# A change to a kernel

A Trainium2 kernel in raw Bass. Each change is traced through the code before it is run; then its result is given, and at the end why.

## The inputs

The reference program's inputs, by name, type and shape:

~~~text
x: float32 [16, 512, 256]
ctx_1024: float32 [16, 1601, 256]
g_xattn: float32 [1]
g_ffn: float32 [1]
L0_xattn_Wq: float32 [256, 256]
L0_xattn_Wk: float32 [256, 256]
L0_xattn_Wv: float32 [256, 256]
L0_xattn_Wo: float32 [256, 256]
L0_xattn_bo: float32 [256]
L0_ffn_gate_w: float32 [8, 256]
L0_ffn_w_gate: float32 [8, 1024, 256]
L0_ffn_w_up: float32 [8, 1024, 256]
L0_ffn_w_down: float32 [8, 256, 1024]
~~~

## The kernel

This version passes the check below. Parts that the changes do not touch are left out, as marked.

~~~python
from contextlib import ExitStack
import concourse.bass as bass
from concourse import mybir
ALU = mybir.AluOpType
ACT = mybir.ActivationFunctionType
AX = mybir.AxisListType
F32 = mybir.dt.float32
BF16 = mybir.dt.bfloat16
U32 = mybir.dt.uint32
P = 128
BATCH = 16
T = 512
D = 256
HEADS = 16
HD = D // HEADS
NT = T // P
NH2 = D // P
GROUPS = 4
GH = HEADS // GROUPS
EXPERTS = 8
SLOTS = T // EXPERTS * 2
INNER = 1024
EPS = 1e-5
NEG = -1e30
PRODUCTS = [(c, rw, rs) for c in range(NH2) for rw, rs in ((0, 0), (0, 1), (1, 0))]
STACK = 6 * HD
ROWS = STACK + 2
MAX_UNITS = [(0, 0, 4), (1, 0, 2), (1, 2, 2)] + [(i, h, 1) for i in (2, 3) for h in range(GH)]
NMAX = len(MAX_UNITS)
# ... lines 30 to 33 left out
SC_BANK = [0, 1, 2, 0, 1, 2, 0, 1, 2, 1]
SC_BEFORE = [6 - NSC, 9 - NSC, 8 - NSC, 0, 1, 2, 3, 4, 5, 7]
PWIDTH = [T - P * j for j in range(NT)]
POFF = [0, 512, 1024, 896]
PALL = sum(PWIDTH)
def starts_job(p):
# ... lines 40 to 46 stand in the diff
            4: [("o", b - 2, 0, 0), ("o", b - 2, 0, 1), ("o+", b - 2, 0), ("ln1+", b + 1, 1)],
            5: [("o", b - 2, 1, 0), ("o", b - 2, 1, 1), ("o+", b - 2, 1)],
            7: [("tx", b + 1, 0), ("tx+", b + 1, 0)], 9: [("tx", b + 1, 1), ("tx+", b + 1, 1)]},
        1: {0: [("stack", b, 2)], 1: [("mt", b, 0), ("mt+", b, 0), ("yt", b - 1, 1)],
            2: [("mrow", b, 0), ("yt+", b - 1, 1)],
# ... lines 52 to 60 left out
        3: {0: [("kstore", b + 1)], 1: [("mt", b, 2), ("mt+", b, 2), ("yt", b - 1, 3)],
            2: [("mrow", b, 2), ("yt+", b - 1, 3)], 3: [("ll", b - 2), ("ll+", b - 2)],
            4: [("v", b + 1, 0, 0), ("v", b + 1, 0, 1), ("v+", b + 1, 0)], 5: [("lt", b - 2), ("lt+", b - 2)],
            6: [("v", b + 1, 1, 0), ("v", b + 1, 1, 1), ("v+", b + 1, 1), ("stack", b + 1, 0)], 7: [("ln1", b + 2, 0)],
            8: [("save", b - 2)], 9: [("ln1", b + 2, 1)], 10: [("stack", b + 1, 1)]},
    }
    for g in range(GROUPS):
        sc = (b, g - 2) if g >= 2 else (b - 1, g + 2)
        pv = (b, g - 3) if g >= 3 else (b - 1, g + 1)
        for k in range(NMAX):
            order.append(("max", b, g, k))
# ... lines 72 to 92 left out
def flamingo(nc, x, ctx_kv, g_xattn, g_ffn, wq, wk, wv, wo, bo, gate_w, w_gate, w_up, w_down, out):
    with ExitStack() as stack:
        def sem(name):
            return stack.enter_context(nc.semaphore(name))
        def sb(ctx, name, shape, dt):
            return ctx.enter_context(nc.sbuf_tensor(name, shape, dt))
        bank = [stack.enter_context(nc.psum_tensor(f"bank{i}", [P, 512], F32)) for i in range(8)]
        max_bank, sc_bank, pv_bank, job_bank = bank[0:2], bank[2:5], bank[5], bank[6:8]
# ... lines 101 to 103 left out
        tok_dram = nc.dram_tensor("tokens", [BATCH * T, 2 * D], BF16, kind="Internal").ap()
        ident = sb(stack, "ident", [P, P], F32)
        identb = sb(stack, "identb", [P, P], BF16)
        aff = sb(stack, "aff", [P, NT, EXPERTS * BATCH], F32)
        tanh_g = sb(stack, "tanh_g", [P, 2], F32)
        passed = {n: sem(f"passed_{n}") for n in ("dve", "pool", "sp")}
        with ExitStack() as ctx:
            attention(nc, ctx, stack, sb, sem, locals())
        with ExitStack() as ctx:
            experts(nc, ctx, sb, sem, locals())
def attention(nc, ctx, stack, sb, sem, g):
    x, ctx_kv, out = g["x"], g["ctx_kv"], g["out"]
    ident, identb, aff, tanh_g, passed = g["ident"], g["identb"], g["aff"], g["tanh_g"], g["passed"]
    max_bank, sc_bank, pv_bank, job_bank = g["max_bank"], g["sc_bank"], g["pv_bank"], g["job_bank"]
    q_dram, k_dram, m_dram, tok_dram = g["q_dram"], g["k_dram"], g["m_dram"], g["tok_dram"]
    mask_qk = sb(ctx, "mask_qk", [P, P], BF16)
    mask_kq = sb(ctx, "mask_kq", [P, P], BF16)
    wT = {n: sb(ctx, f"{n}T", [P, 2, NH2, D], BF16) for n in ("wq", "wk", "wv", "wo")}
    gwT = sb(ctx, "gwT", [P, NH2, 32], F32)
    llT = sb(ctx, "llT", [P, P], F32)
    bias = sb(ctx, "bias", [P, D], F32)
    minus_half = sb(ctx, "minus_half", [P, NT], F32)
# ... lines 126 to 130 left out
    cT = sb(ctx, "cT", [P, 2, NH2, T], BF16)
    parts = {"q": sb(ctx, "q_sb", [P, 3, NH2, T], BF16), "k": sb(ctx, "k_sb", [P, 3, NH2, T], BF16)}
    rest = sb(ctx, "rest", [P, 2, T], F32)
    qs = sb(ctx, "qs", [ROWS, GROUPS, GH, T], BF16)
    ks = sb(ctx, "ks", [ROWS, GROUPS, GH, T], BF16)
    prob = sb(ctx, "prob", [P, 2, GH, PALL], F32)
    v_new = sb(ctx, "v_new", [P, NT, D], F32)
    v_aug = sb(ctx, "v_aug", [P, NT, HEADS, 32], F32)
    mx = sb(ctx, "mx", [P, 2, GH, NT], F32)
    m_parts = sb(ctx, "m_sb", [GH * NT, 2, P], BF16)
    yT = sb(ctx, "yT", [P, T], F32)
    rden = sb(ctx, "rden", [P, NT, GH, 1], F32)
    yq = sb(ctx, "yq", [P, NT, D], F32)
    ynT = sb(ctx, "ynT", [P, 2, NH2, T], BF16)
    x1 = sb(ctx, "x1", [P, NT, D], F32)
    xn2 = sb(ctx, "xn2", [P, NT, D], F32)
    tok = sb(ctx, "tok", [P, NT, 2 * D], BF16)
    xn2T = sb(ctx, "xn2T", [P, NH2, T], F32)
    stats = {n: sb(ctx, f"{n}_stats", [P, NT, 6], F32) for n in ("ln1", "ln2")}
    mean_var = {n: sb(ctx, f"{n}_mv", [P, NT, 2], F32) for n in ("ln1", "ln2")}
    var_eps = {n: sb(ctx, f"{n}_ve", [P, NT], F32) for n in ("ln1", "ln2")}
    rstd = {n: sb(ctx, f"{n}_rstd", [P, NT], F32) for n in ("ln1", "ln2")}
    lmax = sb(ctx, "lmax", [P, NT, 1], F32)
    logit = sb(ctx, "logit", [P, NT, EXPERTS], F32)
# ... lines 155 to 245 stand in the diff
    stored = {n: sem(f"{n}_stored") for n in ("q", "k")}
    mrow_stored, x1_stored, tok_stored = sem("mrow_stored"), sem("x1_stored"), sem("tok_stored")
    filled = {n: sem(f"{n}_filled") for n in JOBS_A_BATCH}
    read = {n: sem(f"{n}_read") for n in JOBS_A_BATCH}
    hi_done = {n: sem(f"{n}_hi_done") for n in ("q", "k", "mt", "tx", "tc", "yb")}
    rest_split = sem("rest_split")
    max_filled, max_read = sem("max_filled"), sem("max_read")
    sc_filled, exp_done = sem("sc_filled"), sem("exp_done")
    pv_filled, pv_read = sem("pv_filled"), sem("pv_read")
    rden_done, vaug_done, res_done = sem("rden_done"), sem("vaug_done"), sem("res_done")
    ln_stats = {n: sem(f"{n}_stats_done") for n in ("ln1", "ln2")}
    ln_aggr = {n: sem(f"{n}_aggr_done") for n in ("ln1", "ln2")}
    ln_var = {n: sem(f"{n}_var_done") for n in ("ln1", "ln2")}
    ln_rstd = {n: sem(f"{n}_rstd_done") for n in ("ln1", "ln2")}
    ln_done = {n: sem(f"{n}_done") for n in ("ln1", "ln2")}
    tok_hi, tok_lo = sem("tok_hi"), sem("tok_lo")
    lmax_done, lexp_done, lsum_done, lrec_done, aff_done = (
        sem(n) for n in ("lmax_done", "lexp_done", "lsum_done", "lrec_done", "aff_done"))
# ... lines 264 to 280 left out
            q = [q for q in steps(b - 1) if starts_job(q) and JOB_BANK[key(q)] == mine]
            if not q:
                return
            q = q[-1]
        wait(pe, read[q[0]], count(q[1], JOBS_A_BATCH[q[0]], key(q)[1] + 1))
    with nc.Block() as block:
        @block.sync
        def _(sp):
            def hold(s, value):
                wait_apart(sp, s, value, passed["sp"])
            def load(b):
                hold(ln_done["ln1"], count(b, NT, 0))
                sp.dma_start(x_t[:, :, :], x[b].rearrange("(i p) d -> p i d", p=P)).then_inc(x_loaded, 16)
                hold(filled["tc"], count(b, NH2, 0))
                sp.dma_start(ctx_t[:, :, :], ctx_kv[b][0:T, :].rearrange("(i p) d -> p i d", p=P)).then_inc(ctx_loaded, 16)
            def piece(body, p):
# ... lines 297 to 299 left out
                elif kind == "res":
                    hold(read["o"], count(b, 2, 0))
                    sp.dma_start(res_t[:, :, :], x[b].rearrange("(i p) d -> p i d", p=P)).then_inc(res_loaded, 16)
                elif kind in ("qstore", "kstore"):
# ... lines 304 to 306 left out
                    for r in range(3):
                        for t in range(NH2):
                            sp.dma_start(dram[2 * t:2 * t + 2, r, :, :], parts[n][:, r, t, :]).then_inc(stored[n], 16)
                elif kind == "stack":
# ... lines 311 to 315 left out
                    for r in (3, 2, 1):
                        src = q_dram[b][gr][0:r].rearrange("r (d h) t -> (r d) (h t)", h=GH)
                        sp.dma_start(qs[at:at + r * HD, gr, :, :].rearrange("p h t -> p (h t)"), src)\
                            .then_inc(stack_loaded[gr], 16)
                        src = k_dram[b][gr][3 - r:4 - r].rearrange("r (d h) t -> r d (h t)", h=GH)
                        src = src.broadcast_to([r, HD, GH * T])
                        sp.dma_start(ks[at:at + r * HD, gr, :, :].rearrange("p h t -> p (h t)"), src)\
                            .then_inc(stack_loaded[gr], 16)
                        at += r * HD
                elif kind == "mrow":
# ... lines 326 to 328 left out
                    sp.dma_start(m_dram[b][gr].rearrange("r a q -> a r q"), m_parts[:, :, :]).then_inc(mrow_stored, 16)
                    hold(mrow_stored, n * 16 + 16)
                    hold(sc_filled, count(b, GROUPS * NSC, (gr + 1 - GROUPS) * NSC))
                    sp.dma_start(qs[STACK:ROWS, gr, :, :], m_dram[b][gr].rearrange("r (h i) q -> r h (i q)", h=GH))\
                        .then_inc(mrow_loaded[gr], 16)
                elif kind == "save":
                    hold(ln_stats["ln2"], count(b, NT, NT))
                    sp.dma_start(out[b].rearrange("(i p) d -> p i d", p=P), x1[:, :, :]).then_inc(x1_stored, 16)
                    hold(tok_lo, count(b, 1, 1))
                    if isinstance(b, int):
                        dst = tok_dram[b * T:(b + 1) * T, :]
# ... lines 340 to 351 stand in the diff
                    free_bank(pe, body, p)
                if key(p) in JOB_BANK:
                    to = job_bank[JOB_BANK[key(p)]]
                if kind == "max":
                    gr, k = p[2], p[3]
# ... lines 357 to 362 left out
                    dst = max_bank[(gr * NMAX + k) % 2]
                    for h in range(nh):
                        nc.tensor.matmul(dst[:, h * w:(h + 1) * w], qs[0:STACK, gr, h0 + h, i * P:(i + 1) * P],
                                         ks[0:STACK, gr, h0 + h, 0:w], start=True, stop=False)
                        last = nc.tensor.matmul(dst[:, h * w + w - P:(h + 1) * w], identb[:, :], mask_qk[:, :],
                                                start=False, stop=True)
                    last.then_inc(max_filled, 1)
                elif kind == "sc":
# ... lines 371 to 376 left out
                    for h in range(nh):
                        for j in tiles:
                            dst = sc_bank[SC_BANK[k]]
                            nc.tensor.matmul(dst[:, at:at + PWIDTH[j]], ks[:, gr, h0 + h, j * P:(j + 1) * P],
                                             qs[:, gr, h0 + h, j * P:T], start=True, stop=False)
                            last = nc.tensor.matmul(dst[:, at:at + P], identb[:, :], mask_kq[:, :],
                                                    start=False, stop=True)
                            at += PWIDTH[j]
                    last.then_inc(sc_filled, 1)
                elif kind == "pv":
# ... lines 387 to 392 left out
                    for h in range(GH):
                        last = nc.tensor.matmul(pv_bank[32 * h:32 * h + 32, j * P:T], v_aug[:, j, gr * GH + h, :],
                                                prob[:, gr % 2, h, POFF[j]:POFF[j] + PWIDTH[j]],
                                                start=(j == 0), stop=(j == NT - 1))
                    if j == NT - 1:
                        last.then_inc(pv_filled, 1)
                elif kind == "mt":
                    gr = p[2]
                    wait(pe, max_read, count(b, GROUPS * NMAX, (gr + 1) * NMAX))
                    nc.tensor.transpose(to[0:GH * NT, 0:P], mx[:, gr % 2, :, :].rearrange("p h i -> p (h i)"),
                                        ident[:, :]).then_inc(filled[kind], 1)
                elif kind == "yt":
                    wait(pe, pv_read, count(b, GROUPS, p[2] + 1))
                    for i in range(NT):
                        last = nc.tensor.transpose(to[:, i * P:(i + 1) * P], yT[:, i * P:(i + 1) * P], ident[:, :])
                    last.then_inc(filled[kind], 1)
                elif kind in ("yb", "tx", "tc", "xt"):
# ... lines 410 to 413 left out
                    elif kind == "tx":
                        wait(pe, ln_done["ln1"], count(b, NT, NT))
# ... lines 416 to 419 left out
                    for i in range(NT):
                        last = nc.tensor.transpose(to[:, i * P:(i + 1) * P], src[:, i, half * P:(half + 1) * P],
                                                   ident[:, :])
                    last.then_inc(filled[kind], 1)
                elif kind in ("q", "k"):
# ... lines 425 to 428 left out
                    for n in range(3 * p[3], 3 * p[3] + 3):
                        c, rw, rs = PRODUCTS[n]
                        last = nc.tensor.matmul(to[:, :], wT["w" + kind][:, rw, c, t * P:(t + 1) * P],
                                                src[:, rs, c, :], start=(n == 0), stop=(n == len(PRODUCTS) - 1))
                    if p[3] == 1:
                        last.then_inc(filled[kind], 1)
                elif kind in ("v", "o"):
# ... lines 436 to 439 left out
                    for n, (c, rw, rs) in enumerate(PRODUCTS):
                        last = nc.tensor.matmul(to[:, i2 * D:(i2 + 1) * D], src[:, rs, c, i * P:(i + 1) * P],
                                                wT["w" + kind][:, rw, c, :], start=(n == 0),
                                                stop=(n == len(PRODUCTS) - 1))
                    if p[3] == 1:
                        last.then_inc(filled[kind], 1)
                elif kind == "ll":
                    wait(pe, read["xt"], count(b, 2, 2))
                    for c in range(NH2):
                        for i in range(NT):
                            last = nc.tensor.matmul(to[32 * i:32 * i + 32, 0:P], gwT[:, c, :],
                                                    xn2T[:, c, i * P:(i + 1) * P],
                                                    start=(c == 0), stop=(c == NH2 - 1))
                    last.then_inc(filled[kind], 1)
                elif kind == "lt":
                    wait(pe, read["ll"], count(b, 1, 1))
                    nc.tensor.transpose(to[:, 0:P], llT[:, :], ident[:, :]).then_inc(filled[kind], 1)
# ... lines 457 to 462 stand in the diff
                if job and (job, key(p)[1]) in JOB_BANK:
                    src = job_bank[JOB_BANK[(job, key(p)[1])]]
                if kind == "sc":
                    gr, k = p[2], p[3]
# ... lines 467 to 475 left out
                elif kind == "pv+":
# ... lines 477 to 479 left out
                    nc.scalar.activation(yT[:, :], pv_bank[:, :], ACT.Copy).then_inc(pv_read, 1)
                elif kind == "mt+":
# ... lines 482 to 484 left out
                    nc.scalar.activation(m_parts[:, 0, :], src[0:GH * NT, 0:P], ACT.Copy, scale=-1.0)\
                        .then_inc(hi_done["mt"], 1)
                elif kind in ("tx+", "tc+", "yb+", "xt+"):
                    half = p[2]
                    dst, user, per = {"tx": (xT, "q", 2), "tc": (cT, "v", 2), "yb": (ynT, "o", 2),
# ... lines 490 to 492 left out
                    if job == "xt":
                        nc.scalar.activation(dst[:, half, :], src[:, :], ACT.Copy).then_inc(read[job], 1)
                    else:
                        nc.scalar.activation(dst[:, 0, half, :], src[:, :], ACT.Copy).then_inc(hi_done[job], 1)
                elif kind in ("q+", "k+"):
# ... lines 498 to 500 left out
                    nc.scalar.activation(parts[job][:, 0, t, :], src[:, :], ACT.Copy).then_inc(hi_done[job], 1)
                elif kind == "v+":
                    wait(act, filled["v"], count(b, 2, p[2] + 1))
                    wait(act, vaug_done, count(b, 1, 0))
                    nc.scalar.activation(v_new[:, 2 * p[2]:2 * p[2] + 2, :],
                                         src[:, :].rearrange("p (i d) -> p i d", i=2), ACT.Copy).then_inc(read["v"], 1)
                elif kind == "ll+":
                    wait(act, filled["ll"], count(b, 1, 1))
                    wait(act, filled["lt"], count(b, 1, 0))
                    nc.scalar.activation(llT[:, :], src[:, 0:P], ACT.Copy).then_inc(read["ll"], 1)
                elif kind == "lt+":
                    wait(act, read["lt"], count(b, 1, 1))
                    wait(act, aff_done, count(b, 1, 0))
                    nc.scalar.activation(lexp[:, :, :], logit[:, :, :], ACT.Exp).then_inc(lexp_done, 1)
            rounds(act, piece)
        @block.vector
        def _(dve):
            def norm_stats(n, src, b, half):
                for i in (2 * half, 2 * half + 1):
                    nc.vector.bn_stats(stats[n][:, i, :], src[:, i, :]).then_inc(ln_stats[n], 1)
                if half == 0:
                    return
                wait_apart(dve, ln_stats[n], count(b, NT, NT), passed["dve"])
                for i in range(NT):
                    nc.vector.bn_aggr(mean_var[n][:, i, :], stats[n][:, i, :]).then_inc(ln_aggr[n], 1)
# ... lines 526 to 528 left out
            def norm_apply(n, dst, src, b, half):
                wait(dve, ln_rstd[n], count(b, 1, 1))
                for i in (2 * half, 2 * half + 1):
                    nc.vector.tensor_scalar(dst[:, i, :], src[:, i, :], mean_var[n][:, i, 0:1],
                                            rstd[n][:, i:i + 1], ALU.subtract, ALU.mult).then_inc(ln_done[n], 1)
            def piece(body, p):
                kind, b = p[0], p[1]
                job = kind[:-1] if kind.endswith("+") else None
                if job and (job, key(p)[1]) in JOB_BANK:
                    src = job_bank[JOB_BANK[(job, key(p)[1])]]
# ... lines 539 to 547 left out
                elif kind == "mt+":
                    wait(dve, hi_done["mt"], count(b, GROUPS, p[2] + 1))
                    nc.vector.scalar_tensor_tensor(m_parts[:, 1, :], src[0:GH * NT, 0:P], -1.0, m_parts[:, 0, :],
                                                   ALU.mult, ALU.subtract).then_inc(read["mt"], 1)
                elif kind in ("tx+", "tc+", "yb+"):
                    half = p[2]
                    dst = {"tx": xT, "tc": cT, "yb": ynT}[job]
# ... lines 555 to 576 left out
                elif kind == "o+":
# ... lines 578 to 583 left out
                    nc.vector.scalar_tensor_tensor(
                        x1[:, 2 * t:2 * t + 2, :], src[:, :].rearrange("p (i d) -> p i d", i=2), tanh_g[:, 0:1],
                        res_t[:, 2 * t:2 * t + 2, :], ALU.mult, ALU.add).then_inc(read["o"], 1)
# ... lines 587 to 599 left out
                elif kind == "vaug":
                    wait(dve, pv_filled, count(b, GROUPS, 0))
                    wait(dve, read["v"], count(b, 2, 2))
                    nc.vector.tensor_copy(v_aug[:, :, :, 0:HD],
                                          v_new[:, :, :].rearrange("p i (h d) -> p i h d", h=HEADS))\
                        .then_inc(vaug_done, 1)
                elif kind == "lt+":
                    wait(dve, filled["lt"], count(b, 1, 1))
                    view = src[:, 0:P].rearrange("p (i e) -> p i e", i=NT)[:, :, 0:EXPERTS]
# ... lines 609 to 611 left out
                    nc.vector.tensor_tensor(logit[:, :, :], view, lmax[:, :, :].broadcast_to([P, NT, EXPERTS]),
                                            ALU.subtract).then_inc(read["lt"], 1)
                    wait(dve, lexp_done, count(b, 1, 1))
                    nc.vector.tensor_reduce(lsum[:, :, 0], lexp[:, :, :], AX.X, ALU.add).then_inc(lsum_done, 1)
                    wait(dve, lsum_done, count(b, 1, 1))
                    nc.vector.reciprocal(lrec[:, :, :], lsum[:, :, :]).then_inc(lrec_done, 1)
                    wait(dve, lrec_done, count(b, 1, 1))
                    dst = aff[:, :, :].rearrange("p i (e b) -> p i e b", b=BATCH)
                    dst = dst[:, :, :, b:b + 1] if isinstance(b, int) else dst[:, :, :, bass.ds(b, 1)]
# ... lines 621 to 626 stand in the diff
            def piece(body, p):
                kind, b = p[0], p[1]
                if kind in ("ln1", "ln2") and p[2] == 1:
                    wait(pool, ln_var[kind], count(b, 1, 1))
                    wait(pool, ln_done[kind], count(b, NT, 0))
                    nc.gpsimd.tensor_tensor(out=rstd[kind][:, :], in0=var_eps[kind][:, :], in1=minus_half[:, :],
                                            op=ALU.pow).then_inc(ln_rstd[kind], 1)
                elif kind in ("q+", "k+"):
                    job, t = kind[0], p[2]
                    wait_apart(pool, read[job], count(b, 2, t + 1), passed["pool"])
                    nc.gpsimd.tensor_copy(parts[job][:, 1, t, :], rest[:, t, :]).then_inc(part_mid, 1)
                    wait(pool, part_mid, count(b, 4, t + (2 if job == "k" else 0) + 1))
                    nc.gpsimd.tensor_tensor(out=parts[job][:, 2, t, :], in0=rest[:, t, :],
                                            in1=parts[job][:, 1, t, :], op=ALU.subtract).then_inc(rest_split, 1)
                elif kind == "res":
                    wait(pool, res_loaded, count(b, 16, 16))
                    nc.gpsimd.tensor_tensor(out=res_t[:, :, :], in0=res_t[:, :, :],
                                            in1=bias[:, :].unsqueeze(1).broadcast_to([P, NT, D]),
                                            op=ALU.add).then_inc(res_done, 1)
                elif kind == "xs":
                    wait(pool, ln_done["ln2"], count(b, NT, NT))
                    wait_apart(pool, tok_stored, count(b, 16, 0), passed["pool"])
                    nc.gpsimd.tensor_copy(tok[:, :, 0:D], xn2[:, :, :]).then_inc(tok_hi, 1)
                    wait(pool, tok_hi, count(b, 1, 1))
# ... lines 651 to 656 stand in the diff
    bank, tok_dram = g["bank"], g["tok_dram"]
    out_rows = g["out"].rearrange("b t d -> (b t) d")
    gate_bank, up_bank, y_bank, tok_bank, w_bank = bank[0:2], bank[2:4], bank[4:6], bank[6], bank[7]
    CHUNK = BATCH // 4
    CHUNKS = BATCH // CHUNK
    IT = INNER // P
# ... lines 663 to 668 left out
    batch_base = sb(ctx, "batch_base", [P, EXPERTS * BATCH], F32)
    row_of = sb(ctx, "row_of", [P, EXPERTS * BATCH], U32)
    gating = sb(ctx, "gating", [P, EXPERTS * BATCH], F32)
    row_now = sb(ctx, "row_now", [P, 2, BATCH], U32)
    gate_now = sb(ctx, "gate_now", [P, 2, BATCH], F32)
    w_raw = {"gate": sb(ctx, "gate_raw", [P, IT, D], F32), "up": sb(ctx, "up_raw", [P, IT, D], F32),
             "down": sb(ctx, "down_raw", [P, NH2, INNER], F32)}
    w_in = {n: sb(ctx, f"{n}T", [P, 2, 2, NH2, INNER], BF16) for n in ("gate", "up")}
    w_out = sb(ctx, "downT", [P, 2, 2, IT, D], BF16)
    rows = sb(ctx, "rows", [P, 2, CHUNK, 2 * D], BF16)
    tokT = sb(ctx, "tokT", [P, 2, 2, NH2, T], BF16)
# ... lines 680 to 687 left out
    S = {n: sem(n) for n in names}
    raw_loaded = {n: sem(f"{n}_raw_loaded") for n in w_raw}
    gathered = [[sem(f"gathered{i}{j}") for j in range(CHUNK)] for i in range(2)]
    scattered = [[sem(f"scattered{i}{j}") for j in range(CHUNK)] for i in range(2)]
    PARTS = ("gate", "up", "down")
    def schedule(pair):
        order = []
        for par in range(2):
            e = pair * 2 + par
            for c in range(CHUNKS):
                nxt = (e, par, c + 1) if c + 1 < CHUNKS else (e + 1, 1 - par, 0)
                aft = (e, par, c + 2) if c + 2 < CHUNKS else (e + 1, 1 - par, c + 2 - CHUNKS)
                last = (e, par, c - 1) if c else (e - 1, 1 - par, CHUNKS - 1)
# ... lines 701 to 739 left out
    with nc.Block() as block:
        @block.sync
        def _(sp):
            src = {"gate": g["w_gate"], "up": g["w_up"], "down": g["w_down"]}
            def piece(p):
                if p[0] == "load":
                    _, e, _, _, n = p
                    wait(sp, S["w_turned"], (e - 1) * WJOBS + 4 * (PARTS.index(n) + 1))
                    sp.dma_start(w_raw[n][:, :, :], src[n][e].rearrange("(o p) i -> p o i", p=P))\
                        .then_inc(raw_loaded[n], 16)
            run(sp, piece, BEFORE, AFTER)
        @block.gpsimd
        def _(pool):
            nc.gpsimd.iota(batch_base[:, :], pattern=[[0, EXPERTS], [T, BATCH]], base=0, channel_multiplier=0,
                           allow_small_or_imprecise_dtypes=True).then_inc(S["base_made"], 1)
            def piece(p):
                kind, e, par, c = p[:4]
                n = e * CHUNKS + c
                if kind == "weights" and is_first(e):
                    k = p[4]
                    wait(pool, S["w_copied"], k + 1)
                    wait(pool, S["w_hi"], k + 1)
                    nc.gpsimd.tensor_tensor(out=weights_dst(par, 1, k), in0=h32[:, k % 2, :],
                                            in1=weights_dst(par, 0, k), op=ALU.subtract).then_inc(S["w_lo"], 1)
                elif kind == "gather":
                    s = p[4]
                    if s == 0:
                        wait(pool, S["row_now_made"], e + 1)
                        wait_apart(pool, S["tok_turned"], (n - 1) * CHUNK, passed["pool"])
                    nc.gpsimd.indirect_dma_start(
                        rows[:, c % 2, s, :], None, tok_dram[:, :],
                        bass.IndirectOffsetOnAxis(ap=row_now[:, par, CHUNK * c + s:CHUNK * c + s + 1], axis=0))\
                        .then_inc(gathered[c % 2][s], 16)
                elif kind == "down":
                    s = p[4]
                    wait_apart(pool, S["y_read"], n * CHUNK + s + 1, passed["pool"])
                    nc.gpsimd.indirect_dma_start(
                        out_rows, bass.IndirectOffsetOnAxis(
                            ap=row_now[:, par, CHUNK * c + s:CHUNK * c + s + 1], axis=0),
                        y[:, c % 2, s, :], None, compute_op=ALU.add).then_inc(scattered[c % 2][s], 16)
            run(pool, piece, BEFORE, AFTER)
            for i in range(2):
                for s in range(CHUNK):
                    pool.wait_ge(scattered[i][s], 16 * EXPERTS * CHUNKS // 2)
        @block.tensor
        def _(pe):
            for i in range(NT):
                last = nc.tensor.transpose(gate_bank[0][:, i * P:(i + 1) * P], aff[:, i, :], ident[:, :])
            last.then_inc(S["rows_turned"], 1)
            def piece(p):
                kind, e, par, c = p[:4]
                n = e * CHUNKS + c
                if kind == "weights":
# ... lines 793 to 799 left out
                    for j in range(4):
# ... lines 801 to 806 left out
                        last = nc.tensor.transpose(weights_bank(e, k)[:, j * P:(j + 1) * P], src, ident[:, :])
                    last.then_inc(S["w_turned"], 1)
                elif kind == "columns" and is_first(e):
# ... lines 810 to 812 left out
                    nc.tensor.transpose(gate_bank[1][:, P:2 * P], top[:, :], ident[:, :]).then_inc(S["top_turned"], 1)
                elif kind == "tok":
# ... lines 815 to 818 left out
                    for j in range(4):
                        last = nc.tensor.transpose(to[:, j * P:(j + 1) * P], rows[:, c % 2, s, j * P:(j + 1) * P],
                                                   identb[:, :])
                    last.then_inc(S["tok_turned"], 1)
                elif kind == "up":
# ... lines 824 to 828 left out
                    for name, banks, freed, filled in (("gate", gate_bank, "silu_done", "gate_filled"),
                                                       ("up", up_bank, "h_done", "up_filled")):
                        wait(pe, S[freed], m - 1)
                        for dh in range(NH2):
                            hi, lo = (w_in[name][:, par, r, dh, it * P:(it + 1) * P] for r in range(2))
# ... lines 834 to 836 left out
                            last = nc.tensor.matmul(banks[it % 2][:, :], lo, xh, start=False, stop=(dh == NH2 - 1))
                        last.then_inc(S[filled], 1)
                elif kind == "down":
# ... lines 840 to 845 left out
                    for it in range(IT):
# ... lines 847 to 850 left out
                        last = nc.tensor.matmul(to, hl, wh, start=False, stop=(it == IT - 1))
                    last.then_inc(S["down_done"], 1)
            run(pe, piece, BEFORE, AFTER)
        @block.scalar
        def _(act):
            def piece(p):
                kind, e, par, c = p[:4]
                n = e * CHUNKS + c
                if kind == "weights":
                    k = p[4]
                    wait(act, S["w_turned"], e * WJOBS + k + 1)
                    if k == 0:
                        wait(act, S["up_filled"], (e - 1) * CHUNKS * IT)
                    if k == 8:
                        wait(act, S["down_done"], (e - 1) * CHUNKS * CHUNK)
                    if is_first(e):
                        wait(act, S["w_lo"], k - 1)
                        nc.scalar.activation(h32[:, k % 2, :], weights_bank(e, k)[:, :], ACT.Copy)\
                            .then_inc(S["w_copied"], 1)
                    nc.scalar.activation(weights_dst(par, 0, k), weights_bank(e, k)[:, :], ACT.Copy)\
                        .then_inc(S["w_hi"], 1)
                elif kind == "up":
                    it = p[4]
                    m = n * IT + it
                    wait(act, S["gate_filled"], m + 1)
                    wait(act, S["h_done"], m - 1)
                    nc.scalar.activation(silu[:, it % 2, :], gate_bank[it % 2][:, :], ACT.Silu)\
                        .then_inc(S["silu_done"], 1)
                    wait(act, S["h_done"], m + 1)
                    if it == 0:
                        wait(act, S["down_done"], (n - 1) * CHUNK)
                    nc.scalar.activation(h[:, c % 2, 0, it, :], h32[:, it % 2, :], ACT.Copy).then_inc(S["h_hi"], 1)
                elif kind == "down":
                    s = p[4]
                    if s % 2 == 0:
                        wait(act, S["down_done"], n * CHUNK + s + 2)
                    wait(act, scattered[c % 2][s], (e * 2 + c // 2) * 16)
                    col = CHUNK * c + s
                    nc.scalar.activation(y[:, c % 2, s, :], y_bank[s // 2][:, (s % 2) * D:(s % 2 + 1) * D],
                                         ACT.Copy, scale=gate_now[:, par, col:col + 1]).then_inc(S["y_read"], 1)
            run(act, piece, BEFORE, AFTER)
        @block.vector
        def _(dve):
# ... lines 894 to 906 left out
            def piece(p):
                kind, e, par, c = p[:4]
                n = e * CHUNKS + c
                if kind == "weights" and not is_first(e):
                    k = p[4]
                    wait(dve, S["w_hi"], e * WJOBS + k + 1)
                    nc.vector.tensor_tensor(weights_dst(par, 1, k), w_bank[:, :], weights_dst(par, 0, k),
                                            ALU.subtract).then_inc(S["w_lo"], 1)
                elif kind == "columns":
                    if is_first(e):
                        dve.wait_ge(S["top_turned"], 1)
                        dve.wait_ge(S["base_made"], 1)
                        nc.vector.tensor_tensor(row_of[:, :], gate_bank[1][:, 0:P], batch_base[:, :], ALU.add)\
                            .then_inc(S["row_made"], 1)
                        nc.vector.tensor_scalar(gating[:, :], gate_bank[1][:, P:2 * P], tanh_g[:, 1:2], None,
                                                ALU.mult).then_inc(S["gating_made"], 1)
                        dve.wait_ge(S["row_made"], 1)
                        dve.wait_ge(S["gating_made"], 1)
                    for s in range(CHUNK):
                        wait(dve, scattered[1][s], (e - 1) * 2 * 16)
                    cols = slice(e * BATCH, (e + 1) * BATCH) if isinstance(e, int) else bass.ds(e * BATCH, BATCH)
                    nc.vector.tensor_copy(row_now[:, par, :], row_of[:, cols]).then_inc(S["row_now_made"], 1)
                    nc.vector.tensor_copy(gate_now[:, par, :], gating[:, cols]).then_inc(S["gate_now_made"], 1)
                elif kind == "tok":
                    s = p[4]
                    wait(dve, S["tok_turned"], n * CHUNK + s + 1)
                    if s == 0:
                        wait(dve, S["up_filled"], (n - 1) * IT)
                    dst = tokT[:, c % 2, :, :, s * P:(s + 1) * P].rearrange("p r d t -> p (r d) t")
                    nc.vector.tensor_copy(dst, tok_bank[:, :].bitcast(BF16)[:, 0:4 * P].rearrange(
                        "p (j t) -> p j t", j=4)).then_inc(S["tok_read"], 1)
                elif kind == "up":
                    it = p[4]
                    m = n * IT + it
                    wait(dve, S["silu_done"], m + 1)
                    wait(dve, S["up_filled"], m + 1)
                    wait(dve, S["h_lo"], m - 1)
                    nc.vector.tensor_tensor(h32[:, it % 2, :], up_bank[it % 2][:, :], silu[:, it % 2, :], ALU.mult)\
                        .then_inc(S["h_done"], 1)
                    wait(dve, S["h_hi"], m + 1)
                    nc.vector.tensor_tensor(h[:, c % 2, 1, it, :], h32[:, it % 2, :], h[:, c % 2, 0, it, :],
                                            ALU.subtract).then_inc(S["h_lo"], 1)
# ... lines 949 to 965 left out
~~~

## The check

Each version is built for the chip and then run in the instruction-level simulator with its race detector on. The run must end, and the outputs must be finite and agree with the reference within bounds. A version can fail by a data race, a semaphore race, a deadlock, NaN or inf, wrong values, a read of memory that it has not written, or a refusal by the build. The simulator fills memory that was never written with NaN and refuses most reads of bytes that still belong to an earlier tile.

## Change 1, to the kernel above

~~~diff
--- before.py
+++ after.py
@@ -40,7 +40,7 @@
     return p[0] in JOBS_A_BATCH and (len(p) < 4 or p[3] == 0)
 def steps(body):
     b = body
-    order = [("ln1", 0, 0), ("ln1", 0, 1)] if isinstance(b, int) and b == -1 else []
+    order = []
     extra = {
         0: {0: [("ln1+", b + 1, 0)], 1: [("mt", b - 1, 3), ("mt+", b - 1, 3), ("yt", b - 1, 0)],
             2: [("mrow", b - 1, 3), ("yt+", b - 1, 0), ("yb", b - 2, 1)], 3: [("yb+", b - 2, 1)],
@@ -155,91 +155,21 @@
     lexp = sb(ctx, "lexp", [P, NT, EXPERTS], F32)
     lsum = sb(ctx, "lsum", [P, NT, 1], F32)
     lrec = sb(ctx, "lrec", [P, NT, 1], F32)
-    with ExitStack() as tmp:
-        w_raw = {n: sb(tmp, f"{n}_raw", [P, NH2, D], F32) for n in ("wq", "wk", "wv", "wo")}
-        gw_raw = sb(tmp, "gw_raw", [EXPERTS, D], F32)
-        gates = sb(tmp, "gates", [P, 2], F32)
-        bo_rep = sb(tmp, "bo_rep", [P, D], F32)
-        loaded, gates_loaded, consts, cast, turned, hi_taken, evac, tanh_done, bias_done = (
-            sem(n) for n in ("loaded", "gates_loaded", "consts", "cast", "turned", "hi_taken", "evac", "tanh_done", "bias_done"))
-        order = [(n, o) for n in ("wq", "wk", "wv", "wo") for o in range(NH2)]
-        def turned_weights(name, o, i, r, src_bank):
-            dst, src = wT[name][:, r, i, o * P:(o + 1) * P], src_bank[:, i * P:(i + 1) * P]
-            if name in ("wq", "wk"):
-                dst = dst.rearrange("p (g d h) -> p g h d", g=2, h=GH)
-                src = src.rearrange("p (g h d) -> p g h d", g=2, h=GH)
-            return dst, src
-        with nc.Block() as block:
-            @block.sync
-            def _(sp):
-                for n in ("wq", "wk", "wv", "wo"):
-                    sp.dma_start(w_raw[n][:, :, :], g[n].rearrange("(o p) i -> p o i", p=P)).then_inc(loaded, 16)
-                sp.dma_start(gw_raw[:, :], g["gate_w"]).then_inc(loaded, 16)
-                sp.dma_start(bo_rep[:, :], g["bo"].partition_broadcast(P)).then_inc(gates_loaded, 16)
-                sp.dma_start(gates[:, 0:1], g["g_xattn"].partition_broadcast(P)).then_inc(gates_loaded, 16)
-                sp.dma_start(gates[:, 1:2], g["g_ffn"].partition_broadcast(P)).then_inc(gates_loaded, 16)
-            @block.gpsimd
-            def _(pool):
-                nc.gpsimd.memset(ident[:, :], 0.0).then_inc(consts, 1)
-                nc.gpsimd.memset(mask_qk[:, :], 0.0).then_inc(consts, 1)
-                nc.gpsimd.memset(mask_kq[:, :], 0.0).then_inc(consts, 1)
-                nc.gpsimd.memset(gwT[:, :, EXPERTS:32], 0.0).then_inc(consts, 1)
-                nc.gpsimd.memset(minus_half[:, :], -0.5).then_inc(consts, 1)
-                nc.gpsimd.memset(v_aug[:, :, :, :], 1.0).then_inc(consts, 1)
-                pool.wait_ge(consts, 6)
-                nc.gpsimd.affine_select(out=ident[:, :], in_=ident[:, :], compare_op=ALU.not_equal, fill=1.0,
-                                        base=0, pattern=[[-1, P]], channel_multiplier=1).then_inc(consts, 1)
-                nc.gpsimd.affine_select(out=mask_qk[:, :], in_=mask_qk[:, :], compare_op=ALU.is_ge, fill=NEG,
-                                        base=0, pattern=[[-1, P]], channel_multiplier=1).then_inc(consts, 1)
-                nc.gpsimd.affine_select(out=mask_kq[:, :], in_=mask_kq[:, :], compare_op=ALU.is_ge, fill=NEG,
-                                        base=0, pattern=[[1, P]], channel_multiplier=-1).then_inc(consts, 1)
-            @block.vector
-            def _(dve):
-                nc.vector.memset(ks[STACK:ROWS, :, :, :], 1.0).then_inc(cast, 1)
-                dve.wait_ge(consts, 9)
-                nc.vector.tensor_copy(identb[:, :], ident[:, :]).then_inc(cast, 1)
-                for n, (name, o) in enumerate(order):
-                    dve.wait_ge(hi_taken, n + 1)
-                    for i in range(NH2):
-                        dst, src = turned_weights(name, o, i, 1, job_bank[n % 2])
-                        hi, _ = turned_weights(name, o, i, 0, job_bank[n % 2])
-                        last = nc.vector.tensor_tensor(dst, src, hi, ALU.subtract)
-                    last.then_inc(evac, 1)
-                dve.wait_ge(gates_loaded, 48)
-                dve.wait_ge(tanh_done, 1)
-                nc.vector.tensor_scalar(bias[:, :], bo_rep[:, :], tanh_g[:, 0:1], None, ALU.mult).then_inc(bias_done, 1)
-            @block.tensor
-            def _(pe):
-                pe.wait_ge(loaded, 80)
-                pe.wait_ge(consts, 9)
-                for n, (name, o) in enumerate(order):
-                    if n >= 2:
-                        pe.wait_ge(evac, n - 1)
-                    for i in range(NH2):
-                        last = nc.tensor.transpose(job_bank[n % 2][:, i * P:(i + 1) * P],
-                                                   w_raw[name][:, o, i * P:(i + 1) * P], ident[:, :])
-                    last.then_inc(turned, 1)
-                n = len(order)
-                pe.wait_ge(evac, n - 1)
-                for i in range(NH2):
-                    last = nc.tensor.transpose(job_bank[n % 2][:, i * EXPERTS:(i + 1) * EXPERTS],
-                                               gw_raw[:, i * P:(i + 1) * P], ident[0:EXPERTS, 0:EXPERTS])
-                last.then_inc(turned, 1)
-            @block.scalar
-            def _(act):
-                act.wait_ge(gates_loaded, 48)
-                nc.scalar.activation(tanh_g[:, :], gates[:, :], ACT.Tanh).then_inc(tanh_done, 1)
-                for n, (name, o) in enumerate(order):
-                    act.wait_ge(turned, n + 1)
-                    for i in range(NH2):
-                        dst, src = turned_weights(name, o, i, 0, job_bank[n % 2])
-                        last = nc.scalar.activation(dst, src, ACT.Copy)
-                    last.then_inc(hi_taken, 1)
-                n = len(order)
-                act.wait_ge(turned, n + 1)
-                act.wait_ge(evac, n)
-                nc.scalar.activation(gwT[:, :, 0:EXPERTS], job_bank[n % 2][:, 0:NH2 * EXPERTS].rearrange(
-                    "p (i c) -> p i c", i=NH2), ACT.Copy).then_inc(evac, 1)
+    w_raw = {n: sb(ctx, f"{n}_raw", [P, NH2, D], F32) for n in ("wq", "wk", "wv", "wo")}
+    gw_raw = sb(ctx, "gw_raw", [EXPERTS, D], F32)
+    gates = sb(ctx, "gates", [P, 2], F32)
+    bo_rep = sb(ctx, "bo_rep", [P, D], F32)
+    w_loaded = {n: sem(f"{n}_loaded") for n in ("wq", "wk", "wv", "wo", "gate_w")}
+    gates_loaded, consts, cast, turned, hi_taken, evac, tanh_done, bias_done = (
+        sem(n) for n in ("gates_loaded", "consts", "cast", "turned", "hi_taken", "evac", "tanh_done", "bias_done"))
+    order = [(n, o) for n in ("wq", "wk", "wv", "wo") for o in range(NH2)]
+    CONSTS = 9
+    def turned_weights(name, o, i, r, src_bank):
+        dst, src = wT[name][:, r, i, o * P:(o + 1) * P], src_bank[:, i * P:(i + 1) * P]
+        if name in ("wq", "wk"):
+            dst = dst.rearrange("p (g d h) -> p g h d", g=2, h=GH)
+            src = src.rearrange("p (g h d) -> p g h d", g=2, h=GH)
+        return dst, src
     x_loaded, ctx_loaded, res_loaded = sem("x_loaded"), sem("ctx_loaded"), sem("res_loaded")
     stack_loaded = [sem(f"stack_loaded{i}") for i in range(GROUPS)]
     mrow_loaded = [sem(f"mrow_loaded{i}") for i in range(GROUPS)]
@@ -340,12 +270,39 @@
                     else:
                         dst = tok_dram[bass.ts(b, T), :]
                     sp.dma_start(dst.rearrange("(i p) d -> p i d", p=P), tok[:, :, :]).then_inc(tok_stored, 16)
+            def load_weights(n):
+                sp.dma_start(w_raw[n][:, :, :], g[n].rearrange("(o p) i -> p o i", p=P)).then_inc(w_loaded[n], 16)
+            load_weights("wq")
             load(0)
+            for n in ("wk", "wv", "wo"):
+                load_weights(n)
+            sp.dma_start(gw_raw[:, :], g["gate_w"]).then_inc(w_loaded["gate_w"], 16)
+            sp.dma_start(bo_rep[:, :], g["bo"].partition_broadcast(P)).then_inc(gates_loaded, 16)
+            sp.dma_start(gates[:, 0:1], g["g_xattn"].partition_broadcast(P)).then_inc(gates_loaded, 16)
+            sp.dma_start(gates[:, 1:2], g["g_ffn"].partition_broadcast(P)).then_inc(gates_loaded, 16)
             rounds(sp, piece)
             sp.wait_ge(x1_stored, 16 * BATCH)
             sp.wait_ge(tok_stored, 16 * BATCH)
         @block.tensor
         def _(pe):
+            pe.wait_ge(consts, CONSTS)
+            for n, (name, o) in enumerate(order):
+                pe.wait_ge(w_loaded[name], 16)
+                if n >= 2:
+                    pe.wait_ge(evac, n - 1)
+                for i in range(NH2):
+                    last = nc.tensor.transpose(job_bank[n % 2][:, i * P:(i + 1) * P],
+                                               w_raw[name][:, o, i * P:(i + 1) * P], ident[:, :])
+                last.then_inc(turned, 1)
+            n = len(order)
+            pe.wait_ge(w_loaded["gate_w"], 16)
+            pe.wait_ge(evac, n - 1)
+            for i in range(NH2):
+                last = nc.tensor.transpose(job_bank[n % 2][:, i * EXPERTS:(i + 1) * EXPERTS],
+                                           gw_raw[:, i * P:(i + 1) * P], ident[0:EXPERTS, 0:EXPERTS])
+            last.then_inc(turned, 1)
+            pe.wait_ge(evac, n + 1)
+            pe.wait_ge(cast, 2)
             def piece(body, p):
                 kind, b = p[0], p[1]
                 if starts_job(p):
@@ -457,6 +414,19 @@
             rounds(pe, piece)
         @block.scalar
         def _(act):
+            act.wait_ge(gates_loaded, 48)
+            nc.scalar.activation(tanh_g[:, :], gates[:, :], ACT.Tanh).then_inc(tanh_done, 1)
+            for n, (name, o) in enumerate(order):
+                act.wait_ge(turned, n + 1)
+                for i in range(NH2):
+                    dst, src = turned_weights(name, o, i, 0, job_bank[n % 2])
+                    last = nc.scalar.activation(dst, src, ACT.Copy)
+                last.then_inc(hi_taken, 1)
+            n = len(order)
+            act.wait_ge(turned, n + 1)
+            act.wait_ge(evac, n)
+            nc.scalar.activation(gwT[:, :, 0:EXPERTS], job_bank[n % 2][:, 0:NH2 * EXPERTS].rearrange(
+                "p (i c) -> p i c", i=NH2), ACT.Copy).then_inc(evac, 1)
             def piece(body, p):
                 kind, b = p[0], p[1]
                 job = kind[:-1] if kind.endswith("+") else None
@@ -621,6 +591,21 @@
                     nc.vector.tensor_tensor(dst.rearrange("p i e o -> p i (e o)"), lexp[:, :, :],
                                             lrec[:, :, :].broadcast_to([P, NT, EXPERTS]),
                                             ALU.mult).then_inc(aff_done, 1)
+            nc.vector.memset(ks[STACK:ROWS, :, :, :], 1.0).then_inc(cast, 1)
+            dve.wait_ge(consts, CONSTS)
+            nc.vector.tensor_copy(identb[:, :], ident[:, :]).then_inc(cast, 1)
+            piece(-1, ("ln1", 0, 0))
+            piece(-1, ("ln1", 0, 1))
+            for n, (name, o) in enumerate(order):
+                dve.wait_ge(hi_taken, n + 1)
+                for i in range(NH2):
+                    dst, src = turned_weights(name, o, i, 1, job_bank[n % 2])
+                    hi, _ = turned_weights(name, o, i, 0, job_bank[n % 2])
+                    last = nc.vector.tensor_tensor(dst, src, hi, ALU.subtract)
+                last.then_inc(evac, 1)
+            dve.wait_ge(gates_loaded, 48)
+            dve.wait_ge(tanh_done, 1)
+            nc.vector.tensor_scalar(bias[:, :], bo_rep[:, :], tanh_g[:, 0:1], None, ALU.mult).then_inc(bias_done, 1)
             rounds(dve, piece)
         @block.gpsimd
         def _(pool):
@@ -651,6 +636,22 @@
                     nc.gpsimd.tensor_tensor(out=tok[:, :, D:2 * D], in0=xn2[:, :, :], in1=tok[:, :, 0:D],
                                             op=ALU.subtract).then_inc(tok_lo, 1)
             part_mid = sem("part_mid")
+            nc.gpsimd.memset(ident[:, :], 0.0).then_inc(consts, 1)
+            nc.gpsimd.memset(mask_qk[:, :], 0.0).then_inc(consts, 1)
+            nc.gpsimd.memset(mask_kq[:, :], 0.0).then_inc(consts, 1)
+            nc.gpsimd.memset(gwT[:, :, EXPERTS:32], 0.0).then_inc(consts, 1)
+            nc.gpsimd.memset(minus_half[:, :], -0.5).then_inc(consts, 1)
+            nc.gpsimd.memset(v_aug[:, :, :, :], 1.0).then_inc(consts, 1)
+            pool.wait_ge(consts, 6)
+            nc.gpsimd.affine_select(out=ident[:, :], in_=ident[:, :], compare_op=ALU.not_equal, fill=1.0,
+                                    base=0, pattern=[[-1, P]], channel_multiplier=1).then_inc(consts, 1)
+            nc.gpsimd.affine_select(out=mask_qk[:, :], in_=mask_qk[:, :], compare_op=ALU.is_ge, fill=NEG,
+                                    base=0, pattern=[[-1, P]], channel_multiplier=1).then_inc(consts, 1)
+            nc.gpsimd.affine_select(out=mask_kq[:, :], in_=mask_kq[:, :], compare_op=ALU.is_ge, fill=NEG,
+                                    base=0, pattern=[[1, P]], channel_multiplier=-1).then_inc(consts, 1)
+            pool.wait_ge(consts, CONSTS)
+            piece(-1, ("ln1", 0, 1))
+            pool.wait_ge(bias_done, 1)
             rounds(pool, piece)
 def experts(nc, ctx, sb, sem, g):
     ident, identb, aff, tanh_g, passed = g["ident"], g["identb"], g["aff"], g["tanh_g"], g["passed"]
~~~

### Trace

1. Hunks in order.
 - `steps`: the prefix `("ln1", 0, 0), ("ln1", 0, 1)` for body -1 becomes `order = []`.
 - Setup block: the `tmp` stack and its own `nc.Block()` go. `w_raw`, `gw_raw`, `gates`, `bo_rep` move to `ctx`. `loaded` becomes five `w_loaded` semaphores. `CONSTS = 9` is new.
 - SP: weight, gate and bias loads are put around `load(0)`.
 - PE: setup transposes into `job_bank[0..1]`, then waits `evac >= n + 1` and `cast >= 2`.
 - Act: tanh, hi parts of `wT`, `gwT`.
 - DVE: `ks` ones rows, `identb`, two `ln1` pieces, lo parts of `wT`, `bias`.
 - Pool: memsets, selects, one `ln1` piece, wait `bias_done >= 1`.

2. The prefix removal. Does batch 0 still get its statistics? DVE calls `piece(-1, ("ln1", 0, 0))` and `piece(-1, ("ln1", 0, 1))` before `rounds`. Pool calls `piece(-1, ("ln1", 0, 1))`, the only half its branch accepts (`p[2] == 1`). PE and Act print no `ln1` branch, and `ln1` is no bank job, so `starts_job` scans do not change unless `JOBS_A_BATCH` holds it; no `filled["ln1"]` use is printed. The SP dispatch at lines 297 to 299 and the DVE branch in lines 587 to 599 are left out. If SP hung a load on `ln1` it would lose one call; the printed lines do not show that. Body -1 still begins with `("ln1+", 0, 0)`, whose `norm_apply` waits `ln_rstd >= 1`, met by the Pool piece.

3. Space. Moved tensors per partition: `w_raw` 4 x 2 x 256 x 4 = 8192 B, `gw_raw` 1024, `gates` 8, `bo_rep` 1024. Before, they were allocated on top of every printed `ctx` tensor, and no `sb` call is printed after the `tmp` stack closed. The peak is therefore what it was; the bytes are merely held longer, and are freed with `ctx` ahead of `experts`. Semaphores grow by four, with printed ones below the 256 on the core, of which some are reserved.

4. The removed Block took with it a join of all engines before the main loop. Everything setup writes and the main loop reads needs a wait or an explicit drain that covers it. The list: `ident`, `identb`, `mask_qk`, `mask_kq`, `gwT`, `minus_half`, `v_aug` ones, `ks[STACK:ROWS]`, `wT`, `tanh_g`, `bias`, and the job banks.

5. Pool constants. Six memsets give `consts` 1..6, `pool.wait_ge(consts, 6)`, three selects give 9. PE has `pe.wait_ge(consts, CONSTS)` at its head, covering `ident`, both masks, `gwT[:, :, 8:32]` and the ones of `v_aug`. DVE waits 9 before copying `ident` and, later, before `vaug` overwrites `v_aug[..., 0:HD]`. Pool itself waits 9 before `pow` reads `minus_half`, which matters because the Trainium skill's GPSIMD page says consecutive Pool instructions are no barrier between cores. All closed.

6. `identb` and the ones rows of `ks`. DVE raises `cast` to 1 and 2; PE waits 2 before its first main-loop matmul. SP stack DMAs write `ks[at:at + r * HD]`: for r = 3, 2, 1 these are 48 + 32 + 16 = 96 rows if `at` starts at 0, so rows 0..95; the memset has rows 96..97. The start of `at` sits in left-out lines, but STACK = 6 * 16 = 96 fits. No common bytes.

7. Weight turning, n = 0. PE waits `w_loaded["wq"] >= 16` (one DMA per semaphore), writes bank 0, `turned` = 1. Act waits 1, writes hi, `hi_taken` = 1. DVE waits 1, writes lo from bank 0 minus hi, `evac` = 1. At n = 2 PE waits `evac >= 1`, so bank 0 has been read by both Act and DVE. At n = 7 it waits 6, covering n = 5 in bank 1. For the gate weights n = 8: `w_loaded["gate_w"] >= 16`, `evac >= 7`, so n = 6 has left bank 0; `turned` = 9. Act waits `turned >= 9` and `evac >= 8`, writes `gwT`, `evac` = 9.

8. Can `evac` be met by different increments? It has two writers. Act's single increment is issued only after `evac >= 8`, which needs all eight DVE ones, so values 1..8 are always DVE's and 9 is always Act's. PE's `evac >= n + 1` = 9 therefore means every hi, lo and `gwT` write is over, and that both job banks have been read. The first main-loop bank write on PE comes behind it. The bank hazard closes.

9. `tanh_g` and `bias`. Act waits `gates_loaded >= 48`, all three DMAs at 16, then Tanh. DVE waits 48 and `tanh_done >= 1`, writes `bias`. Pool waits `bias_done >= 1` before `rounds`, where `res` reads `bias`. DVE's own later read of `tanh_g` in `o+` sits behind its `tanh_done` wait. The `experts` read is in a later Block.

10. Deadlock search. SP issues `wq`, then `load(0)`, whose holds carry `count(0, NT, 0)` and `count(0, NH2, 0)`, both zero as before, then the rest without waits. Pool's constants need nothing. DVE needs `consts` and, for `ln1`, presumably `x_loaded`, both available without other engines. DVE then needs `hi_taken` from Act, Act needs `gates_loaded` from SP and `turned` from PE, PE needs `w_loaded`, `consts` and earlier `evac`. Pool's `pow` needs `ln_var` from DVE, issued ahead of the weight loop; `bias_done` comes from DVE's straight line, which never waits on Pool beyond `consts`. No cycle.

11. DVE's `ln1` piece uses `wait_apart(dve, ln_stats[n], count(0, NT, NT), passed["dve"])` outside `rounds`. The helper is left out. The call was in DVE's second piece of body -1 before and is in its second piece now, so any running total on `passed` keeps its order. `bn_aggr` and the pow's `ln_done` wait for batch 0 (zero) are unchanged.

12. Names. Inside each engine function `n`, `o`, `i`, `last`, `dst`, `src`, `hi` become locals; the printed `piece` bodies that use them assign their own. `g[n]` for weights resolves in `attention`'s dict, since SP assigns no `g`. `piece` and `part_mid` are defined above the calls. Operands are the same as in the removed Block, with the same engines and memories.

13. Weighing. The riskiest new access is PE's first main-loop write to a job bank and read of `wT`, with no Block end between; `pe.wait_ge(evac, n + 1)` at 9 closes it. The remaining doubt lies in left-out lines, SP's load trigger and `wait_apart`. The forecast is a pass.

Verdict before the run: it passes the check (chance of passing: 86 in 100).

### Result

The version passed the check.

## Why change 1 passed

A near version failed with a data race:

~~~text
PsumBankConflict: PSUM bank conflict (core 0): PE WRITE(bank6) and the earlier Activation READ(bank6) both use PSUM bank 6, partitions 0-31, and nothing orders them: the earlier instruction is Activation instruction #18 and engine PE is only synchronized with Activation instructions through #17.
Prior Instruction I-4711 : ACT Activation wait:S[evac]>=8 out=[dt.float32@gwT_set:[[64, 128], [32, 2], [1, 8]]] in=[dt.float32@bank6_set:[[512, 128], [1, 16]], 0, 1, 0] func=ActivationFunctionType.Copy  update:S[evac]++1
[cut]
~~~

From that version to this one (the hunks that bear on the fault; 8 others are left out):

~~~diff
--- before.py
+++ after.py
@@ -291,4 +296,5 @@
                 last.then_inc(turned, 1)
             n = len(order)
+            pe.wait_ge(w_loaded["gate_w"], 16)
             pe.wait_ge(evac, n - 1)
             for i in range(NH2):
@@ -296,4 +302,6 @@
                                            gw_raw[:, i * P:(i + 1) * P], ident[0:EXPERTS, 0:EXPERTS])
             last.then_inc(turned, 1)
+            pe.wait_ge(evac, n + 1)
+            pe.wait_ge(cast, 2)
             def piece(body, p):
                 kind, b = p[0], p[1]
~~~

The removed setup `nc.Block()` was what separated the setup's use of `job_bank` from the main loop's. In one Block the easiest break is bank 6, `job_bank[0]`: at n = 8, `n % 2` is 0, and Act copies `job_bank[n % 2][:, 0:NH2 * EXPERTS]` into `gwT` after `evac >= 8`. PE's last setup wait before its own n = 8 transposes is only `pe.wait_ge(evac, n - 1)`, 7, which cannot cover that later Act read. The passing version adds `pe.wait_ge(evac, n + 1)`: 9 is reached only by Act's own increment on that copy.

The near version lacks this line. Its message names Act instruction #18: one Tanh, then 8 x 2 hi copies, gives 17, so #18 is the `gwT` copy, with 16 elements per partition read from bank 6 and `S[evac]>=8`. PE was ordered only through #17 and wrote bank 6. The rule is in the message, and the Trainium skill's PSUM page agrees: two engines on one bank and quadrant at once collide. That page makes it a hardware error; on a chip, not run.

The added wait `cast >= 2` guards `identb` and the ones rows of `ks`, and `bias_done >= 1` guards `bias`. The printed hunks show that the near version lacks the `cast` wait; whether it has the `bias_done` wait is not printed. No message names either.

The trace in hindsight. The forecast was right. Steps 7 and 8 decided it: PE reuses bank 0 at `evac >= 7`, and only the wait for 9 covers Act's `gwT` copy, the access in the near version's message. One reason in step 5 is false: the wait for 9 does not matter for `minus_half`, whose memset is already covered by `pool.wait_ge(consts, 6)`, and in `pow` each core reads only the partitions of `minus_half` that it wrote itself, so the hazard between cores does not arise there. The conclusion of step 5 stands. Recounted: 8192 B of `w_raw`, 13 semaphores against 9, 48 + 32 + 16 = 96 rows, `evac` 8 from DVE plus 1 from Act. Steps resting on left-out lines or a guess include 2 (SP and DVE dispatch of `ln1`, and what body -1 begins with), 3 (no `sb` call after the `tmp` stack closed), 6 (the start of `at`), 10 (`x_loaded` "presumably"), 11 (`wait_apart`, and the second piece of body -1) and 12 (only the printed bodies). The pass settles, for the simulator, the two doubts left open: SP's load trigger and `wait_apart`.

To carry over. When a setup Block is merged into the main one, check for each PSUM bank the setup used that a wait or a barrier puts the main loop's first writer after the last setup reader, and not only the count that sufficed inside the setup loop.
